# A change to a kernel

A Trainium2 kernel in Tile for eight cores. Each change is traced through the code before it is run; then its result is given, and at the end why.

## The inputs

From the reference program:

~~~python
kernel_name = 'mk_xattn_ffn_d1_seqx_r2_16bc8c'
~~~

The reference program's inputs, by name, type and shape, before any split over the cores:

~~~text
x: bfloat16 [4, 1024, 1024]
ctx_2048: bfloat16 [4, 1024, 1024]
L0_ffn_pweight: bfloat16 [1024, 1024, 4]
L0_ffn_nweight: bfloat16 [1024, 1024, 4]
L0_ffn_exps: bfloat16 [4]
L0_ffn_bexps: bfloat16 [4]
L0_ffn_mask_weight: bfloat16 [4]
L0_ffn_scale: bfloat16 [1]
L0_ffn_pbias: bfloat16 [1024, 4]
L0_ffn_nbias: bfloat16 [1024, 4]
L0_ffn_biasscale: bfloat16 [1]
~~~

## The kernel

This version passes the check below.

~~~python
from concourse import bass, mybir
from concourse.libnrt import CoreAddress, get_dma_mask_from_physical, logical_to_physical_core_id
BF = mybir.dt.bfloat16
F32 = mybir.dt.float32
ACT = mybir.ActivationFunctionType
ALU = mybir.AluOpType
ENG = mybir.EngineType
PSUM = bass.MemoryType.PSUM
EPS = 1e-5
MAGIC = 12582912.0
BIG = 1e30
L_MIN, L_MAX = 1e-18, 1e18
NJ = 4
NHP = 8
def input_shard_spec():
    batch = (("core_a", "core_b"), None, None)
    rows = (("core_a", "core_b", "hbm"), None, None)
    return {
        "x": batch,
        "ctx_2048": batch,
        "L0_ffn_pweight": rows,
        "L0_ffn_nweight": rows,
    }
def blocks_of(J):
    return [(2 * J + 1, 64, 64), (2 * J, 0, 128)] + [(t, 0, 128) for t in range(2 * J)]
def units_of(J):
    bl = blocks_of(J)
    if J == 0:
        return [[(hp, bl), (hp + 1, bl)] for hp in range(0, NHP, 2)]
    if J == 1:
        return [[(hp, bl)] for hp in range(NHP)]
    if J == 2:
        out = []
        for hp in range(0, NHP, 2):
            out += [[(hp, bl[:4])], [(hp, bl[4:]), (hp + 1, bl[:2])], [(hp + 1, bl[2:])]]
        return out
    return [u for hp in range(NHP) for u in ([(hp, bl[:4])], [(hp, bl[4:])])]
TUNE = {}
JORD = (0, 1, 2, 3)
DVE_MASK = (1, 2, 3)
class Plan:
    def __init__(self, rings, tune, lat=0.13, slack=0.1):
        self.tasks, self.of, self.marks, self.tune = [], {}, {}, tune
        self.rings = {k: [n, []] for k, n in rings.items()}
        self.lat, self.slack = lat, slack
    def add(self, key, eng, dur, fn, deps=(), takes=(), frees=(), marks=(), alts=None):
        if alts:
            eng = self.tune.get(("eng",) + key, eng)
            dur, run = alts[eng], fn
            fn = lambda: run(self.of[key]["eng"])
        kind = key if isinstance(key, str) or key[0] == "w" else key[:2]
        t = dict(key=key, eng=eng, dur=dur, fn=fn, deps=list(deps), takes=list(takes), frees=list(frees),
                 kind=kind, alts=alts, bias=self.tune.get(kind, 0.0))
        self.tasks.append(t)
        self.of[key] = t
        self.marks[key] = (key, dur)
        for k, off in marks:
            self.marks[k] = (key, off)
    def order(self):
        users = {t["key"]: [] for t in self.tasks}
        for t in self.tasks:
            for d in t["deps"]:
                users[self.marks[d][0]].append(t["key"])
        rank = {}
        def path(k):
            if k not in rank:
                rank[k] = 0.0
                rank[k] = self.of[k]["dur"] + max([self.lat + path(u) for u in users[k]], default=0.0)
            return rank[k]
        for t in self.tasks:
            path(t["key"])
        start, free, released, held = {}, {}, {}, {}
        out = []
        def ring_at(name, more):
            n, log = self.rings[name]
            i = len(log) + more - n
            return 0.0 if i < 0 else released.get((name, log[i]) if i < len(log) else None)
        def after_deps(t):
            at = 0.0
            for d in t["deps"]:
                k, off = self.marks[d]
                at = max(at, start[k] + off + (0.0 if self.of[k]["eng"] == t["eng"] else self.lat))
            return at
        def rings_for(t, at):
            picks, more = [], {}
            for names, label in t["takes"]:
                best = None
                for nm in names:
                    r = ring_at(nm, more.get(nm, 0))
                    if r is not None and (best is None or r < best[0] - 1e-9 and best[0] > at):
                        best = (r, nm)
                if best is None:
                    return None
                at = max(at, best[0])
                picks.append((best[1], label))
                more[best[1]] = more.get(best[1], 0) + 1
            return at, picks
        waits = {t["key"]: len(t["deps"]) for t in self.tasks}
        avail = [(t, 0.0) for t in self.tasks if not t["deps"]]
        while avail:
            per = {}
            for n, (t, at) in enumerate(avail):
                r = rings_for(t, at) if t["takes"] else (at, ())
                if r is not None:
                    a = max(r[0], free.get(t["eng"], 0.0))
                    per.setdefault(t["eng"], []).append((a, n, r[1], rank[t["key"]] + t["bias"]))
            assert per, [t["key"] for t, _ in avail]
            best = None
            for c in per.values():
                t0 = min(q[0] for q in c) + self.slack
                q = max((q for q in c if q[0] <= t0), key=lambda q: q[3])
                if best is None or q[0] < best[0]:
                    best = q
            a, n, picks, _ = best
            t = avail.pop(n)[0]
            for nm, label in picks:
                self.rings[nm][1].append(label)
                held[label] = nm
            start[t["key"]] = a
            free[t["eng"]] = a + t["dur"]
            for label in t["frees"]:
                released[held[label], label] = a + t["dur"] + self.lat
            out.append((a, t))
            for u in users[t["key"]]:
                waits[u] -= 1
                if not waits[u]:
                    avail.append((self.of[u], after_deps(self.of[u])))
        assert len(out) == len(self.tasks)
        self.held = held
        return out
def kernel(tc, ins, outs):
    nc = tc.nc
    x_d, ctx_d = ins["x"], ins["ctx_2048"]
    p_d, n_d = ins["L0_ffn_pweight"], ins["L0_ffn_nweight"]
    out_d = outs[0]
    group = [list(range(8))]
    par = nc.sync.partition_id() % 2
    gpar = nc.gpsimd.partition_id() % 2
    with (
        tc.sbuf_pool(name="keep", bufs=1) as keep,
        tc.sbuf_pool(name="stage", bufs=5) as stage,
        tc.sbuf_pool(name="work", bufs=2) as work,
        tc.sbuf_pool(name="small", bufs=4) as small,
        tc.tile_pool(name="ps_s", bufs=3, space=PSUM) as ps_s,
        tc.tile_pool(name="ps_o", bufs=1, space=PSUM) as ps_o,
        tc.tile_pool(name="ps_m", bufs=1, space=PSUM) as ps_m,
    ):
        ctx = [stage.tile([128, 1024], BF, name="ctx") for _ in range(8)]
        x = keep.tile([128, NJ, 1024], BF, name="x")
        v = keep.tile([128, 8, 16, 66], BF, name="v")
        kT = keep.tile([128, NHP, 1024], BF, name="kT")
        qT = keep.tile([128, NJ, NHP, 128], BF, name="qT")
        pn = keep.tile([128, 2, 4096], BF, name="pn")
        th = pn
        wsh = keep.tile([128, 8, 128], BF, name="wsh")
        wall = [keep.tile([128, 8, 4, 128], BF, name="wall%d" % g) for g in range(2)]
        pts = [keep.tile([128, 2, 1024], BF, name="pt%d" % i) for i in range(4)]
        pts0 = [keep.tile([128, 2, 256], BF, name="pz%d" % i) for i in range(NHP)]
        x1 = keep.tile([128, NJ, 1024], BF, name="x1")
        ev = [keep.tile([128, 2, 7, 512], BF, name="ev%d" % J) for J in range(NJ)]
        bias_b = keep.tile([128, 1024], BF, name="bias_b")
        inv = keep.tile([128, NJ, 16], F32, name="inv")
        safe = keep.tile([128, 8], BF, name="safe")
        safes = keep.tile([128, 8, 8], BF, name="safes")
        n_safe = keep.tile([128, 1], mybir.dt.int32, name="n_safe")
        x_rows = x_d[0].rearrange("(J p c) d -> c J p d", p=128, c=2)
        def load_x(J):
            nc.sync.dma_start(out=x[:, J, :], in_=x_rows[bass.ds(par, 1), J].rearrange("c p d -> p (c d)"))
        def load_ctx(t):
            nc.sync.dma_start(out=ctx[t][:], in_=ctx_d[0][128 * t : 128 * t + 128, :])
        def load_w(i, h):
            src = (p_d, n_d)[i].rearrange("o i n -> o (i n)")
            nc.sync.dma_start(out=pn[:, i, 2048 * h : 2048 * h + 2048], in_=src[:, 2048 * h : 2048 * h + 2048])
        def small_load(name, n):
            t = keep.tile([128, n], BF, name=name.lower())
            nc.scalar.dma_start(out=t[:], in_=ins["L0_ffn_" + name][:].unsqueeze(0).to_broadcast([128, n]))
            return t
        exps, bexps = small_load("exps", 4), small_load("bexps", 4)
        maskw = small_load("mask_weight", 4)
        scale, bscale = small_load("scale", 1), small_load("biasscale", 1)
        pb = keep.tile([128, 8, 4], BF, name="pb")
        nb = keep.tile([128, 8, 4], BF, name="nb")
        nc.scalar.dma_start(out=pb[:], in_=ins["L0_ffn_pbias"].rearrange("(p j) n -> p j n", j=8))
        nc.scalar.dma_start(out=nb[:], in_=ins["L0_ffn_nbias"].rearrange("(p j) n -> p j n", j=8))
        ident = keep.tile([128, 128], BF, name="ident")
        both = keep.tile([128, 2, 128], BF, name="both")
        step = keep.tile([128, 128], BF, name="step")
        eye2 = keep.tile([128, 2, 64], BF, name="eye2")
        past2 = keep.tile([128, 2, 64], BF, name="past2")
        past = keep.tile([128, 64], BF, name="past")
        mhalf = keep.tile([128, 1], F32, name="mhalf")
        ones = keep.tile([128, 128], BF, name="ones")
        warm = keep.tile([128, 1], F32, name="warm")
        def constants():
            nc.vector.memset(ident[:], 0.0)
            nc.vector.memset(both[:], 0.0)
            nc.vector.memset(mhalf[:], -0.5)
            nc.vector.memset(v[:, :, :, 64:66], 1.0)
            for pt in pts0 + pts:
                nc.vector.memset(pt[:, :, 0:64], 0.0)
            nc.vector.memset(ones[:], 1.0)
            nc.vector.memset(past2[:], 1.0)
            nc.scalar.activation(warm[:], mhalf[:], ACT.Exp)
            nc.gpsimd.affine_select(
                ident[:], ident[:], pattern=[[-1, 128]], compare_op=ALU.not_equal, fill=1.0, base=0,
                channel_multiplier=1,
            )
            for c in range(2):
                for h in range(2):
                    nc.gpsimd.affine_select(
                        both[64 * h : 64 * h + 64, c, :], both[64 * h : 64 * h + 64, c, :], pattern=[[-1, 128]],
                        compare_op=ALU.is_ge, fill=-BIG, base=c, channel_multiplier=2,
                    )
            for blk in range(2):
                nc.gpsimd.tensor_copy(eye2[0:64, blk, :], ident[0:64, 0:64])
                nc.gpsimd.tensor_copy(eye2[64:128, blk, :], ident[64:128, 64:128])
        def past_mask():
            for c in range(2):
                nc.gpsimd.affine_select(
                    past2[:, c, :], past2[:, c, :], pattern=[[2, 64]], compare_op=ALU.is_ge, fill=0.0, base=c,
                    channel_multiplier=-1,
                )
            nc.gpsimd.tensor_copy(past[:], past2[:, bass.ds(gpar, 1), :].rearrange("p c f -> p (c f)"))
        def mask_past(J, hp):
            d = pt_of[J, hp][:, :, 64:192].rearrange("p e (b j) -> p e b j", b=2)
            nc.vector.tensor_tensor(
                d, d, past[:].unsqueeze(1).unsqueeze(1).to_broadcast([128, 2, 2, 64]), op=ALU.mult
            )
        def parity_mask():
            nc.gpsimd.tensor_copy(step[:], both[:, bass.ds(gpar, 1), :].rearrange("p c f -> p (c f)"))
        def ln_stats(src):
            st = small.tile([128, 2, 6], F32, name="st")
            for k in range(2):
                nc.vector.bn_stats(st[:, k, :], src[:, 512 * k : 512 * k + 512])
            return ln_aggr(st)
        def ln_aggr(st):
            mv = small.tile([128, 2], F32, name="mv")
            nc.vector.bn_aggr(mv[:], st[:])
            return mv
        def ln_rs(mv):
            rs = small.tile([128, 1], F32, name="rs")
            nc.gpsimd.tensor_scalar(rs[:], mv[:, 1:2], EPS, 1.0, op0=ALU.add, op1=ALU.mult)
            nc.gpsimd.tensor_tensor(rs[:], rs[:], mhalf[:], op=ALU.pow)
            return mv, rs
        def ln_apply(src, dst, mv, rs):
            nc.vector.tensor_scalar(dst, src, mv[:, 0:1], rs[:], op0=ALU.subtract, op1=ALU.mult)
        def bank(key, dtype, n):
            pool, name = {"m": (ps_m, "misc"), "s": (ps_s, "s"), "o": (ps_o, "po")}[plan.held[key]]
            return pool.tile([128, n], dtype, name=name)
        live = {}
        def turn(key, src):
            live[key] = bank(key, BF, 1024)
            for i in range(8):
                nc.tensor.transpose(live[key][:, 128 * i : 128 * i + 128], src[:, 128 * i : 128 * i + 128], ident[:])
        def turned(key, dst, eng="DVE"):
            (nc.vector.tensor_copy if eng == "DVE" else nc.scalar.copy)(
                dst, live[key][:].rearrange("p (i f) -> p i f", i=8)
            )
        def copy_v(t, eng):
            dst, src = v[:, t, :, 0:64], ctx[t][:].rearrange("p (h d) -> p h d", d=64)
            if eng is nc.scalar:
                nc.scalar.copy(dst, src)
            else:
                eng.tensor_copy(dst, src)
        xn, xst = {}, {}
        def stats_x(J):
            xst[J] = ln_stats(x[:, J, :])
        def norm_x(J):
            xn[J] = work.tile([128, 1024], BF, name="xn")
            ln_apply(x[:, J, :], xn[J][:], *xst[J])
        pt_of, at_of, cols_of, po_of, exps_due = {}, {}, {}, {}, {}
        n_pt, at_of_hq = [0], {}
        def scores(J, unit, key):
            s = ps_s.tile([128, 2, 512], F32, name="s")
            c, due = 0, []
            for hp, blocks in unit:
                if (J, hp) not in pt_of:
                    if J:
                        pt_of[J, hp] = pts[n_pt[0] % len(pts)]
                        n_pt[0] += 1
                    else:
                        pt_of[J, hp] = pts0[hp]
                    at_of[J, hp], cols_of[J, hp] = 64, {}
                pt, at, c0 = pt_of[J, hp], at_of[J, hp], c
                mask = bool(blocks[0][1]) and J not in DVE_MASK
                if mask:
                    for e in range(2):
                        r = slice(64 * e, 64 * e + 64)
                        nc.tensor.matmul(
                            s[:, e, c : c + 128], step[r, :], eye2[r].rearrange("p b j -> p (b j)"),
                            start=c == 0, stop=False, skip_group_check=True,
                        )
                for t, q0, w in blocks:
                    for e in range(2):
                        r = slice(64 * e, 64 * e + 64)
                        nc.tensor.matmul(
                            s[:, e, c : c + w], kT[r, hp, 128 * t : 128 * t + 128], qT[r, J, hp, q0 : q0 + w],
                            start=c == 0 and not mask, stop=True, skip_group_check=True,
                        )
                    cols_of[J, hp][t] = at + (c - c0) - (128 - w)
                    c += w
                due.append((pt, at, s, c0, c))
                at_of[J, hp] = at + c - c0
            exps_due[key] = due
        def exps_of(key):
            for pt, at, s, c0, c in exps_due[key]:
                nc.scalar.activation(pt[:, :, at : at + c - c0], s[:, :, c0:c], ACT.Exp, scale=0.125)
        def values(J, hp):
            pt, cols, hq = pt_of[J, hp], cols_of[J, hp], hp // 2
            if hp % 2 == 0:
                po_of[J, hq] = ps_o.tile([128, 4, 65], F32, name="po")
            po = po_of[J, hq]
            order = list(range(2 * J + 2))
            for e in range(2):
                for i, t in enumerate(order):
                    nc.tensor.matmul(
                        po[:, 2 * (hp % 2) + e, :], pt[:, e, cols[t] : cols[t] + 128], v[:, t, 2 * hp + e, 0:65],
                        start=i == 0, stop=i == len(order) - 1,
                    )
        def attended(J, hq):
            po = po_of[J, hq]
            rl = inv[:, J, 4 * hq : 4 * hq + 4].unsqueeze(2)
            nc.vector.reciprocal(rl, po[:, :, 64:65])
            at_of_hq[J, hq] = at_sb = small.tile([128, 4, 64], BF, name="at_sb")
            nc.vector.tensor_tensor(at_sb[:], po[:, :, 0:64], rl.to_broadcast([128, 4, 64]), op=ALU.mult)
        def add_x(J, hq, eng):
            sl, at_sb = slice(256 * hq, 256 * hq + 256), at_of_hq[J, hq]
            eng.tensor_tensor(x1[:, J, sl], at_sb[:].rearrange("p h d -> p (h d)"), x[:, J, sl], op=ALU.add)
        cn = keep.tile([128, 4], F32, name="cn")
        diag = keep.tile([128, 4, 128], BF, name="diag")
        def prep_tanh():
            nc.scalar.activation(cn[:], maskw[:], ACT.Tanh, scale=0.5)
        def prep_cn():
            nc.gpsimd.tensor_scalar(cn[:], cn[:], 1.0, 0.25, op0=ALU.add, op1=ALU.mult)
            nc.gpsimd.tensor_tensor(cn[:], cn[:], exps[:], op=ALU.mult)
            nc.gpsimd.tensor_tensor(cn[:], cn[:], scale[:].to_broadcast([128, 4]), op=ALU.mult)
        def prep_diag():
            for n in range(4):
                nc.scalar.activation(diag[:, n, :], ident[:], ACT.Copy, scale=cn[:, n : n + 1])
        def tanh_w(i, q):
            sl = slice(1024 * q, 1024 * q + 1024)
            nc.scalar.activation(pn[:, i, sl], pn[:, i, sl], ACT.Tanh, scale=0.5)
        def soft_w(q, eng):
            sl = slice(1024 * q, 1024 * q + 1024)
            eng.tensor_tensor(pn[:, 0, sl], pn[:, 0, sl], pn[:, 1, sl], op=ALU.subtract)
        def build_w(g):
            wv = pn[:, 0, :].rearrange("p (i n) -> p i n", n=4)
            live["bw", g] = wp = bank(("bw", g), F32, 512)
            for k in range(4):
                ib = 4 * g + k
                for n in range(4):
                    nc.tensor.matmul(
                        wp[:, 128 * k : 128 * k + 128], wv[:, 128 * ib : 128 * ib + 128, n], diag[:, n, :],
                        start=n == 0, stop=n == 3,
                    )
        def built_w(g):
            nc.vector.tensor_copy(wsh[:, 4 * g : 4 * g + 4, :], live["bw", g][:].rearrange("p (k f) -> p k f", k=4))
        bias_t = {}
        def bias_sum():
            d = small.tile([128, 8, 4], F32, name="bd")
            nc.vector.tensor_tensor(d[:], pb[:], nb[:], op=ALU.subtract)
            nc.vector.tensor_tensor(d[:], d[:], bexps[:].unsqueeze(1).to_broadcast([128, 8, 4]), op=ALU.mult)
            r = small.tile([128, 8], F32, name="br")
            nc.vector.reduce_sum(r[:], d[:], axis=mybir.AxisListType.X)
            nc.vector.tensor_scalar(r[:], r[:], 1.0, -1.0, op0=ALU.min, op1=ALU.max)
            nc.vector.tensor_scalar(r[:], r[:], 15.0, MAGIC, op0=ALU.mult, op1=ALU.add)
            nc.vector.tensor_scalar(r[:], r[:], -MAGIC, 1.0 / 15.0, op0=ALU.add, op1=ALU.mult)
            rb = small.tile([128, 8], BF, name="brb")
            nc.vector.tensor_scalar(rb[:], r[:], bscale[:, 0:1], None, op0=ALU.mult)
            bias_t["rb"] = rb
        bias_row = nc.dram_tensor("bias_row", [1024], BF)
        def bias_put():
            nc.scalar.dma_start(out=bias_row[:].rearrange("(p j) -> p j", j=8), in_=bias_t["rb"][:])
        def bias_get():
            nc.scalar.dma_start(out=bias_b[:], in_=bias_row[:].unsqueeze(0).to_broadcast([128, 1024]))
        x1b, x2, x2T, x1cs, x1st = {}, {}, {}, {}, {}
        parts = (slice(0, 512), slice(512, 768), slice(768, 1024))
        def part_stats(J, k):
            if J not in x1cs:
                x1cs[J] = small.tile([128, 3, 6], F32, name="stx")
            nc.vector.bn_stats(x1cs[J][:, k, :], x1[:, J, parts[k]])
            if k == 2:
                x1st[J] = ln_aggr(x1cs[J])
        def ffn_bias(J):
            x1b[J] = work.tile([128, 1024], BF, name="x1b")
            nc.gpsimd.tensor_tensor(x1b[J][:], x1[:, J, :], bias_b[:], op=ALU.add)
        def ffn_norm(J):
            x2[J] = work.tile([128, 1024], BF, name="xn")
            ln_apply(x1[:, J, :], x2[J][:], *x1st[J])
        def ffn_turned(J):
            x2T[J] = work.tile([128, 8, 128], BF, name="x2T")
            turned(("T2", J), x2T[J][:])
        def chunks_of(J):
            return [(0, 4), (4, 8)] if J != JORD[-1] else [(0, 4), (4, 6), (6, 8)]
        def ffn_mm(J, h):
            live["F", J, h] = yp = bank(("F", J, h), F32, 512)
            a, b = chunks_of(J)[h]
            for ib in range(8):
                nc.tensor.matmul(
                    yp[:, 0 : 128 * (b - a)].rearrange("p (r f) -> p r f", r=b - a), x2T[J][:, ib, :],
                    wall[ib // 4][:, a:b, ib % 4, :], start=ib == 0, stop=ib == 7,
                )
        def ffn_out(J, h):
            a, b = chunks_of(J)[h]
            sl = slice(128 * a, 128 * b)
            nc.vector.tensor_tensor(x1[:, J, sl], live["F", J, h][:, 0 : 128 * (b - a)], x1b[J][:, sl], op=ALU.add)
        sems_of = {}
        for J in JORD:
            for h in range(len(chunks_of(J))):
                sems_of[J, h] = len(sems_of) + 2
        def ship(J, h):
            send(J, h, cc, cc.sems[sems_of[J, h]])
            store(J, h)
        def arrived(J, h):
            a, b = chunks_of(J)[h]
            return ev[J][:, a // 4, :, 128 * (a % 4) : 128 * (a % 4) + 128 * (b - a)]
        def send(J, h, cc, sem, entry=False):
            a, b = chunks_of(J)[h]
            for arm in tc.SwitchCoreId([ENG.Pool], n=128):
                r = arm.logical % 8
                base = arm.logical - r
                def phys(k):
                    return logical_to_physical_core_id(base + k, arm.node_id_4)
                if r == 0:
                    if entry:
                        cc.wait_entry_barrier(synchronizes=[arrived(J, h)])
                    inc = sum(get_dma_mask_from_physical(phys(k), phys(0)).bit_count() for k in range(1, 8))
                    cc.wait_inc(sem, inc, acquire=[arrived(J, h)])
                else:
                    to = CoreAddress.from_physical(phys(0))
                    cc.remote_dma(
                        arrived(J, h)[:, r - 1],
                        x1[:, J, 128 * a : 128 * b],
                        remote_sem=sem,
                        pid=to.pnc,
                        routing_id=to.rid,
                        dma_engine_mask=get_dma_mask_from_physical(phys(r), phys(0)),
                    )
        def store(J, h):
            a, b = chunks_of(J)[h]
            o = out_d.rearrange("b (J p c) d -> J p b c d", p=128, c=2)[J][:, :, :, 128 * a : 128 * b]
            two = b - a < 4
            def batch(q, b4):
                q.dma_start(out=o[:, b4], in_=arrived(J, h)[:, 2 * b4 - 1 : 2 * b4 + 1, :])
            for arm in tc.SwitchCoreId([ENG.SP], n=128):
                if arm.logical % 8 == 0:
                    nc.sync.dma_start(out=o[:, 0, 0], in_=x1[:, J, 128 * a : 128 * b])
                    nc.sync.dma_start(out=o[:, 0, 1], in_=arrived(J, h)[:, 0])
                    for b4 in (1,) if two else (1, 2, 3):
                        batch(nc.sync, b4)
            if two:
                for arm in tc.SwitchCoreId([ENG.Pool], n=128):
                    if arm.logical % 8 == 0:
                        for b4 in (2, 3):
                            batch(nc.gpsimd, b4)
        def count_safe():
            flat = inv[:].rearrange("p J h -> p (J h)")
            ge = small.tile([128, 64], F32, name="ge")
            nc.vector.tensor_scalar(ge[:], flat, 1.0 / L_MAX, None, op0=ALU.is_ge)
            le = small.tile([128, 64], F32, name="le")
            nc.vector.tensor_scalar(le[:], flat, 1.0 / L_MIN, None, op0=ALU.is_le)
            nc.vector.tensor_tensor(ge[:], ge[:], le[:], op=ALU.mult)
            one = small.tile([128, 1], F32, name="one")
            nc.vector.reduce_sum(one[:], ge[:], axis=mybir.AxisListType.X)
            nc.vector.tensor_copy(safe[:], one[:].to_broadcast([128, 8]))
        def share_safe():
            sem = cc.sems[2 + len(sems_of)]
            inc = cc.remote_dma_broadcast_einops(safes[:], safe[:], remote_sem=sem, repeat="R p i -> S p R i")
            cc.wait_inc(sem, inc, acquire=[safes[:]])
        def sum_safe():
            live["safe"] = tot = bank("safe", F32, 512)
            nc.tensor.matmul(
                tot[0:1, 0:64], ones[:, 0:1], safes[:].rearrange("p r i -> p (r i)"), start=True, stop=True
            )
        def total_safe():
            one = small.tile([128, 1], F32, name="one")
            nc.vector.reduce_sum(one[0:1, :], live["safe"][0:1, 0:64], axis=mybir.AxisListType.X)
            nc.vector.tensor_copy(n_safe[0:1, :], one[0:1, :])
        def allowed_keys():
            two = work.tile([128, 2, 512], BF, name="x1b")
            nc.gpsimd.memset(two[:], 1.0)
            for c in range(2):
                nc.gpsimd.affine_select(
                    two[:, c, 0:256], two[:, c, 0:256], pattern=[[-1, 256]], compare_op=ALU.is_ge, fill=0.0, base=c,
                    channel_multiplier=2,
                )
            m = work.tile([128, 2, 512], BF, name="xn")
            nc.gpsimd.tensor_copy(m[:, 0, 0:256], two[:, bass.ds(gpar, 1), 0:256].rearrange("p c f -> p (c f)"))
            nc.vector.tensor_scalar(m[:, 1, 0:256], m[:, 0, 0:256], 3e38, -3e38, op0=ALU.mult, op1=ALU.add)
            return m
        def exact_attention(J, m):
            nk = 256 * (J + 1)
            for h in range(16):
                hp, r = h // 2, slice(64 * (h % 2), 64 * (h % 2) + 64)
                s = ps_s.tile([128, 1024], F32, name="s")
                for k in range(0, nk, 512):
                    w = min(512, nk - k)
                    nc.tensor.matmul(s[:, k : k + w], qT[r, J, hp, :], kT[r, hp, k : k + w], start=True, stop=True)
                nc.vector.tensor_tensor(s[:, nk - 256 : nk], s[:, nk - 256 : nk], m[:, 0, 0:256], op=ALU.mult)
                nc.vector.tensor_tensor(s[:, nk - 256 : nk], s[:, nk - 256 : nk], m[:, 1, 0:256], op=ALU.add)
                top = small.tile([128, 1], F32, name="top")
                nc.vector.reduce_max(top[:], s[:, 0:nk], axis=mybir.AxisListType.X)
                nc.vector.tensor_scalar(top[:], top[:], -0.125, None, op0=ALU.mult)
                p = work.tile([128, 1024], BF, name="x1b")
                l = small.tile([128, 1], F32, name="l")
                nc.scalar.activation(p[:, 0:nk], s[:, 0:nk], ACT.Exp, bias=top[:], scale=0.125, accum_out=l[:])
                tp = ps_m.tile([128, 1024], BF, name="misc")
                for t in range(2 * J + 2):
                    nc.tensor.transpose(tp[:, 128 * t : 128 * t + 128], p[:, 128 * t : 128 * t + 128], ident[:])
                pT = work.tile([128, 8, 128], BF, name="x2T")
                nc.vector.tensor_copy(pT[:].rearrange("p t q -> p (t q)")[:, 0:nk], tp[:, 0:nk])
                po = ps_o.tile([128, 64], F32, name="po")
                for t in range(2 * J + 2):
                    nc.tensor.matmul(po[:], pT[:, t, :], v[:, t, h, 0:64], start=t == 0, stop=t == 2 * J + 1)
                nc.vector.reciprocal(l[:], l[:])
                sl = slice(64 * h, 64 * h + 64)
                nc.vector.scalar_tensor_tensor(x1[:, J, sl], po[:], l[:], x[:, J, sl], op0=ALU.mult, op1=ALU.add)
        def exact_ffn(J, cc):
            st = small.tile([128, 2, 6], F32, name="st")
            for k in range(2):
                nc.vector.bn_stats(st[:, k, :], x1[:, J, 512 * k : 512 * k + 512])
            x1st[J] = ln_rs(ln_aggr(st))
            ffn_bias(J)
            ffn_norm(J)
            plan.held.update({("T2", J): "m", ("F", J, 0): "m", ("F", J, 1): "m"})
            turn(("T2", J), x2[J][:])
            ffn_turned(J)
            for h in range(len(chunks_of(J))):
                plan.held["F", J, h] = "m"
                ffn_mm(J, h)
                ffn_out(J, h)
                send(J, h, cc, cc.sems[sems_of[J, h] - 2], entry=J == 0 and h == 0)
                store(J, h)
        def gather_w(g):
            inc = cc.remote_dma_broadcast_einops(
                wall[g][:], wsh[:, 4 * g : 4 * g + 4, :], remote_sem=cc.sems[g], repeat="R p i o -> S p R i o"
            )
            cc.wait_inc(cc.sems[g], inc, acquire=[wall[g][:]])
        rings = {"s": 3, "o": 1, "m": 1, "pt": 4, "xn": 2, "x1b": 2, "x2T": 2}
        plan = Plan(rings, TUNE, slack=TUNE.get("slack", 0.1))
        add = plan.add
        loads = [("c", 0), ("x", 0), ("c", 1), ("w", 0, 0), ("w", 1, 0), ("x", 1), ("c", 2), ("c", 3), ("w", 0, 1),
                 ("w", 1, 1), ("x", 2), ("c", 4), ("c", 5), ("x", 3), ("c", 6), ("c", 7)]
        add("power", "DMA", 2.8, lambda: None)
        for key in loads:
            deps = ["power"]
            if key[0] == "c":
                t = key[1]
                if t >= 5:
                    deps += [("cv", t - 5), ("Tc", t - 5)]
                fn = lambda t=t: load_ctx(t)
            elif key[0] == "x":
                fn = lambda J=key[1]: load_x(J)
            else:
                fn = lambda i=key[1], h=key[2]: load_w(i, h)
            add(key, "DMA", 1.46 if key[0] == "w" else 0.73, fn, deps)
        add("small", "DMA2", 9.5, lambda: None)
        add("ident", "Pool", 2.6, lambda: None)
        add("masks", "Pool", 2.6, parity_mask, ["ident"])
        add("past", "Pool", 0.7, past_mask, ["masks"])
        add("prep_tanh", "ACT", 0.1, prep_tanh, ["small"])
        add("prep_cn", "Pool", 0.6, prep_cn, ["prep_tanh"])
        add("prep_diag", "ACT", 0.8, prep_diag, ["prep_cn"])
        add("bias_sum", "DVE", 1.4, bias_sum, ["small"])
        add("bias_put", "ACT", 0.1, bias_put, ["bias_sum"])
        add("bias_get", "ACT", 0.1, bias_get, ["bias_put"])
        add("bias", "DMA3", 5.0, lambda: None, ["bias_get"])
        nc_eng = {"ACT": nc.scalar, "Pool": nc.gpsimd, "DVE": nc.vector}
        for t in range(8):
            add(("cv", t), "ACT" if t < 2 else "Pool", 0.95, lambda e, t=t: copy_v(t, nc_eng[e]), [("c", t)],
                alts={"ACT": 0.95, "Pool": 0.98, "DVE": 0.36})
            add(("Tc", t), "PE", 1.06 if t < 2 else 0.6, lambda t=t: turn(("Tc", t), ctx[t][:]), [("c", t), "ident"],
                takes=[(("m", "s"), ("Tc", t))])
            add(("Kc", t), "DVE", 0.6, lambda e, t=t: turned(("Tc", t), kT[:, :, 128 * t : 128 * t + 128], e),
                [("Tc", t)], frees=[("Tc", t)], alts={"DVE": 0.6, "ACT": 0.93})
        for J in range(NJ):
            add(("st", J), "DVE", 1.35, lambda J=J: stats_x(J), [("x", J)])
            add(("rs", J), "Pool", 0.8, lambda J=J: xst.__setitem__(J, ln_rs(xst[J])), [("st", J)])
            add(("xn", J), "DVE", 0.46, lambda J=J: norm_x(J), [("rs", J)], takes=[(("xn",), ("xn", J))])
            add(("Tx", J), "PE", 0.6 if J else 1.06, lambda J=J: turn(("Tx", J), xn[J][:]), [("xn", J), "ident"],
                takes=[(("m", "s"), ("Tx", J))], frees=[("xn", J)])
            add(("Qx", J), "DVE", 0.6, lambda e, J=J: turned(("Tx", J), qT[:, J], e), [("Tx", J)],
                frees=[("Tx", J)], alts={"DVE": 0.6, "ACT": 0.93})
        def unit_pe(u, J):
            return sum(0.066 * (len(bl) - (0.5 if bl[0][1] else 0) + (bl[0][1] > 0 and J not in DVE_MASK)) for _, bl in u)
        def unit_act(u):
            return sum(0.06 + 1.667e-3 * sum(w for _, _, w in bl) for _, bl in u)
        seen, chain = set(), []
        for n_J, J in enumerate(JORD):
            units = units_of(J)
            done = {}
            for i in range(0, len(units), 2):
                pair = units[i : i + 2]
                key = ("S", J, i)
                deps = [("Qx", J), "masks"] + [("Kc", t) for t in range(2 * J + 2)] + chain[-1:]
                takes = [(("s",), ("s", J, i + k)) for k in range(len(pair))]
                for u in pair:
                    for hp, _ in u:
                        if J and (J, hp) not in seen:
                            seen.add((J, hp))
                            takes.append((("pt",), ("pt", J, hp)))
                d = [unit_pe(u, J) for u in pair]
                add(key, "PE", sum(d) + 0.25,
                    lambda J=J, i=i, pair=pair: [scores(J, u, (J, i + k)) for k, u in enumerate(pair)],
                    deps, takes=takes, marks=[(("u", J, i), d[0] + 0.12)])
                for k, u in enumerate(pair):
                    add(("E", J, i + k), "ACT", unit_act(u), lambda J=J, n=i + k: exps_of((J, n)),
                        [key if k else ("u", J, i)] + ([("E", J, i + k - 1)] if i + k else []),
                        frees=[("s", J, i + k)])
                    for hp, bl in u:
                        done.setdefault(hp, []).append(("E", J, i + k))
                        if J in DVE_MASK and bl[0][1]:
                            add(("M", J, hp), "DVE", 0.24, lambda J=J, hp=hp: mask_past(J, hp),
                                [("E", J, i + k), "past"])
                            done[hp].append(("M", J, hp))
                chain.append(key)
            for hp in range(NHP):
                hq = hp // 2
                add(("V", J, hp), "PE", 0.066 * (2 * J + 2) + 0.05, lambda J=J, hp=hp: values(J, hp),
                    done[hp] + [("cv", t) for t in range(2 * J + 2)]
                    + ([("V", J, hp - 1)] if hp else [("V", JORD[n_J - 1], 7)] if n_J else []),
                    takes=[] if hp % 2 else [(("o",), ("o", J, hq))], frees=[("pt", J, hp)] if J else [])
                if hp % 2:
                    add(("N", J, hq), "DVE", 0.6, lambda J=J, hq=hq: attended(J, hq), [("V", J, hp)],
                        frees=[("o", J, hq)])
                    add(("A", J, hq), "DVE", 0.25, lambda e, J=J, hq=hq: add_x(J, hq, nc_eng[e]), [("N", J, hq)],
                        alts={"DVE": 0.25, "Pool": 0.7})
        for q in range(4):
            for i in range(2):
                add(("tw", i, q), "ACT", 0.9, lambda i=i, q=q: tanh_w(i, q), [("w", i, q // 2)])
            add(("sw", q), "DVE", 0.63, lambda e, q=q: soft_w(q, nc_eng[e]), [("tw", 0, q), ("tw", 1, q)],
                alts={"DVE": 0.63, "Pool": 2.2})
        for g in range(2):
            add(("bw", g), "PE", 1.15, lambda g=g: build_w(g), [("sw", 2 * g), ("sw", 2 * g + 1), "prep_diag"],
                takes=[(("m", "s"), ("bw", g))])
            add(("wc", g), "DVE", 0.6, lambda g=g: built_w(g), [("bw", g)], frees=[("bw", g)])
            add(("gi", g), "Pool", 0.2, lambda g=g: gather_w(g), [("wc", g)] + ([("gi", 0)] if g else []))
            add(("ga", g), "GATHER", 4.8, lambda: None, [("gi", g)])
        last_f, last_w = [], []
        for J in JORD:
            add(("p", J, 0), "DVE", 0.62, lambda J=J: part_stats(J, 0), [("A", J, 0), ("A", J, 1)])
            add(("p", J, 1), "DVE", 0.33, lambda J=J: part_stats(J, 1), [("A", J, 2), ("p", J, 0)])
            add(("p", J, 2), "DVE", 0.45, lambda J=J: part_stats(J, 2), [("A", J, 3), ("p", J, 1)])
            add(("rs2", J), "Pool", 0.8, lambda J=J: x1st.__setitem__(J, ln_rs(x1st[J])), [("p", J, 2)])
            add(("xb", J), "Pool", 2.15, lambda J=J: ffn_bias(J), ["bias", ("rs2", J)],
                takes=[(("x1b",), ("x1b", J))])
            add(("n2", J), "DVE", 0.46, lambda J=J: ffn_norm(J), [("rs2", J)], takes=[(("xn",), ("x2", J))])
            add(("T2", J), "PE", 0.6, lambda J=J: turn(("T2", J), x2[J][:]), [("n2", J)],
                takes=[(("m", "s"), ("T2", J))], frees=[("x2", J)])
            add(("C2", J), "DVE", 0.6, lambda J=J: ffn_turned(J), [("T2", J)], takes=[(("x2T",), ("x2T", J))],
                frees=[("T2", J)])
            nh = len(chunks_of(J))
            for h in range(nh):
                w = (chunks_of(J)[h][1] - chunks_of(J)[h][0]) / 4
                add(("F", J, h), "PE", 2.15 * w, lambda J=J, h=h: ffn_mm(J, h),
                    [("C2", J), ("ga", 0), ("ga", 1)] + last_f, takes=[(("m", "s"), ("F", J, h))],
                    frees=[("x2T", J)] if h == nh - 1 else [])
                add(("Y", J, h), "DVE", 0.68 * w, lambda J=J, h=h: ffn_out(J, h), [("F", J, h), ("xb", J)],
                    frees=[("F", J, h)] + ([("x1b", J)] if h == nh - 1 else []))
                add(("sh", J, h), "Pool", 0.4, lambda J=J, h=h: ship(J, h), [("Y", J, h)])
                add(("fly", J, h), "FLY", 0.0, lambda: None, [("sh", J, h)], marks=[(("in", J, h), 3.3)])
                add(("wr", J, h), "WR", (2.95 if w == 1 else 1.5) + (1.7 if J == JORD[-1] and h == nh - 1 else 0.0), lambda: None, [("in", J, h)] + last_w)
                last_f, last_w = [("F", J, h)], [("wr", J, h)]
        add("count_safe", "DVE", 0.6, count_safe, [("N", JORD[-1], 3)])
        add("share_safe", "Pool", 0.2, share_safe, ["count_safe"])
        add("fly_safe", "FLY", 3.0, lambda: None, ["share_safe"])
        add("sum_safe", "PE", 0.1, sum_safe, ["fly_safe"], takes=[(("m", "s"), "safe")])
        add("total_safe", "DVE", 0.2, total_safe, ["sum_safe"], frees=["safe"])
        shared = [w[:] for w in wall] + [e[:] for e in ev] + [safes[:]]
        with (
            tc.collective(replica_groups=group, shared_outs=shared, sems=3 + len(sems_of)) as cc,
            tc.manual_schedule(),
        ):
            constants()
            for _, t in plan.order():
                t["fn"]()
        total = nc.values_load(n_safe[0:1, 0:1], min_val=0, max_val=65536 * 8)
        with tc.If(total < 65536 * 8):
            with tc.collective(replica_groups=group, shared_outs=[e[:] for e in ev], sems=len(sems_of)) as cc:
                m = allowed_keys()
                for J in range(NJ):
                    exact_attention(J, m)
                    exact_ffn(J, cc)
~~~

## The check

Each version is built for the chip and then run in the instruction-level simulator with its race detector on. The run must end, and the outputs must be finite and agree with the reference within bounds. A version can fail by a data race, a semaphore race, a deadlock, NaN or inf, wrong values, a read of memory that it has not written, or a refusal by the build. The simulator fills memory that was never written with NaN and refuses most reads of bytes that still belong to an earlier tile. Tile gives a tile its slot at its first write; tiles of one tag take their slots in the order in which the code first writes them, while other ready work may be reordered; a deadlock over slots is found when the kernel is built.

## Change 1, to the kernel above

~~~diff
--- before.py
+++ after.py
@@ -38,6 +38,7 @@
 TUNE = {}
 JORD = (0, 1, 2, 3)
 DVE_MASK = (1, 2, 3)
+PAIRED = (2, 3)
 class Plan:
     def __init__(self, rings, tune, lat=0.13, slack=0.1):
         self.tasks, self.of, self.marks, self.tune = [], {}, {}, tune
@@ -50,7 +51,7 @@
             fn = lambda: run(self.of[key]["eng"])
         kind = key if isinstance(key, str) or key[0] == "w" else key[:2]
         t = dict(key=key, eng=eng, dur=dur, fn=fn, deps=list(deps), takes=list(takes), frees=list(frees),
-                 kind=kind, alts=alts, bias=self.tune.get(kind, 0.0))
+                 kind=kind, alts=alts, bias=self.tune.get(kind, 0.0) + (self.tune.get(key, 0.0) if key != kind else 0.0))
         self.tasks.append(t)
         self.of[key] = t
         self.marks[key] = (key, dur)
@@ -136,6 +137,7 @@
     group = [list(range(8))]
     par = nc.sync.partition_id() % 2
     gpar = nc.gpsimd.partition_id() % 2
+    vpar = nc.vector.partition_id() % 2
     with (
         tc.sbuf_pool(name="keep", bufs=1) as keep,
         tc.sbuf_pool(name="stage", bufs=5) as stage,
@@ -145,10 +147,10 @@
         tc.tile_pool(name="ps_o", bufs=1, space=PSUM) as ps_o,
         tc.tile_pool(name="ps_m", bufs=1, space=PSUM) as ps_m,
     ):
-        ctx = [stage.tile([128, 1024], BF, name="ctx") for _ in range(8)]
+        ctx = [stage.tile([128, 1024], BF, name="ctx") for _ in range(8 + len(PAIRED))]
         x = keep.tile([128, NJ, 1024], BF, name="x")
         v = keep.tile([128, 8, 16, 66], BF, name="v")
-        kT = keep.tile([128, NHP, 1024], BF, name="kT")
+        kT = [keep.tile([128, 2, NHP, 128], BF, name="kT%d" % i) for i in range(4)]
         qT = keep.tile([128, NJ, NHP, 128], BF, name="qT")
         pn = keep.tile([128, 2, 4096], BF, name="pn")
         th = pn
@@ -168,6 +170,11 @@
             nc.sync.dma_start(out=x[:, J, :], in_=x_rows[bass.ds(par, 1), J].rearrange("c p d -> p (c d)"))
         def load_ctx(t):
             nc.sync.dma_start(out=ctx[t][:], in_=ctx_d[0][128 * t : 128 * t + 128, :])
+        ctx_rows = ctx_d[0].rearrange("(i c p) d -> c i p d", p=128, c=2)
+        def load_own(n):
+            nc.sync.dma_start(
+                out=ctx[8 + n][:], in_=ctx_rows[bass.ds(par, 1), PAIRED[n]].rearrange("c p d -> p (c d)")
+            )
         def load_w(i, h):
             src = (p_d, n_d)[i].rearrange("o i n -> o (i n)")
             nc.sync.dma_start(out=pn[:, i, 2048 * h : 2048 * h + 2048], in_=src[:, 2048 * h : 2048 * h + 2048])
@@ -294,7 +301,7 @@
                     for e in range(2):
                         r = slice(64 * e, 64 * e + 64)
                         nc.tensor.matmul(
-                            s[:, e, c : c + w], kT[r, hp, 128 * t : 128 * t + 128], qT[r, J, hp, q0 : q0 + w],
+                            s[:, e, c : c + w], kT[t // 2][r, t % 2, hp, :], qT[r, J, hp, q0 : q0 + w],
                             start=c == 0 and not mask, stop=True, skip_group_check=True,
                         )
                     cols_of[J, hp][t] = at + (c - c0) - (128 - w)
@@ -411,6 +418,19 @@
         def ship(J, h):
             send(J, h, cc, cc.sems[sems_of[J, h]])
             store(J, h)
+        def swap_keys(n, i):
+            sem = cc.sems[3 + len(sems_of) + n]
+            for arm in tc.SwitchCoreId([ENG.Pool], n=128):
+                r = arm.logical % 8
+                def phys(k):
+                    return logical_to_physical_core_id(arm.logical - r + k, arm.node_id_4)
+                to = CoreAddress.from_physical(phys(r ^ 1))
+                mine, other = kT[i][:, r % 2], kT[i][:, 1 - r % 2]
+                cc.remote_dma(
+                    mine, mine, remote_sem=sem, pid=to.pnc, routing_id=to.rid,
+                    dma_engine_mask=get_dma_mask_from_physical(phys(r), phys(r ^ 1)),
+                )
+                cc.wait_inc(sem, get_dma_mask_from_physical(phys(r ^ 1), phys(r)).bit_count(), acquire=[other])
         def arrived(J, h):
             a, b = chunks_of(J)[h]
             return ev[J][:, a // 4, :, 128 * (a % 4) : 128 * (a % 4) + 128 * (b - a)]
@@ -493,9 +513,10 @@
             for h in range(16):
                 hp, r = h // 2, slice(64 * (h % 2), 64 * (h % 2) + 64)
                 s = ps_s.tile([128, 1024], F32, name="s")
-                for k in range(0, nk, 512):
-                    w = min(512, nk - k)
-                    nc.tensor.matmul(s[:, k : k + w], qT[r, J, hp, :], kT[r, hp, k : k + w], start=True, stop=True)
+                for t in range(2 * J + 2):
+                    nc.tensor.matmul(
+                        s[:, 128 * t : 128 * t + 128], qT[r, J, hp, :], kT[t // 2][r, t % 2, hp, :], start=True, stop=True
+                    )
                 nc.vector.tensor_tensor(s[:, nk - 256 : nk], s[:, nk - 256 : nk], m[:, 0, 0:256], op=ALU.mult)
                 nc.vector.tensor_tensor(s[:, nk - 256 : nk], s[:, nk - 256 : nk], m[:, 1, 0:256], op=ALU.add)
                 top = small.tile([128, 1], F32, name="top")
@@ -547,13 +568,17 @@
             if key[0] == "c":
                 t = key[1]
                 if t >= 5:
-                    deps += [("cv", t - 5), ("Tc", t - 5)]
+                    deps += [("cv", t - 5)] + ([("Tc", t - 5)] if (t - 5) // 2 not in PAIRED else [])
                 fn = lambda t=t: load_ctx(t)
             elif key[0] == "x":
                 fn = lambda J=key[1]: load_x(J)
             else:
                 fn = lambda i=key[1], h=key[2]: load_w(i, h)
             add(key, "DMA", 1.46 if key[0] == "w" else 0.73, fn, deps)
+        for n in range(len(PAIRED)):
+            t = 3 + n
+            add(("k", n), "DMA", 0.73, lambda n=n: load_own(n),
+                ["power", ("cv", t)] + ([("Tc", t)] if t // 2 not in PAIRED else []))
         add("small", "DMA2", 9.5, lambda: None)
         add("ident", "Pool", 2.6, lambda: None)
         add("masks", "Pool", 2.6, parity_mask, ["ident"])
@@ -569,10 +594,19 @@
         for t in range(8):
             add(("cv", t), "ACT" if t < 2 else "Pool", 0.95, lambda e, t=t: copy_v(t, nc_eng[e]), [("c", t)],
                 alts={"ACT": 0.95, "Pool": 0.98, "DVE": 0.36})
-            add(("Tc", t), "PE", 1.06 if t < 2 else 0.6, lambda t=t: turn(("Tc", t), ctx[t][:]), [("c", t), "ident"],
-                takes=[(("m", "s"), ("Tc", t))])
-            add(("Kc", t), "DVE", 0.6, lambda e, t=t: turned(("Tc", t), kT[:, :, 128 * t : 128 * t + 128], e),
-                [("Tc", t)], frees=[("Tc", t)], alts={"DVE": 0.6, "ACT": 0.93})
+            if t // 2 not in PAIRED:
+                add(("Tc", t), "PE", 1.06 if t < 2 else 0.6, lambda t=t: turn(("Tc", t), ctx[t][:]),
+                    [("c", t), "ident"], takes=[(("m", "s"), ("Tc", t))])
+                add(("Kc", t), "DVE", 0.6, lambda e, t=t: turned(("Tc", t), kT[t // 2][:, t % 2], e), [("Tc", t)],
+                    frees=[("Tc", t)], alts={"DVE": 0.6, "ACT": 0.93})
+        for n, i in enumerate(PAIRED):
+            add(("Tk", n), "PE", 0.6, lambda n=n: turn(("Tk", n), ctx[8 + n][:]), [("k", n), "ident"],
+                takes=[(("m", "s"), ("Tk", n))])
+            add(("Kk", n), "DVE", 0.6,
+                lambda n=n, i=i: turned(("Tk", n), kT[i][:, bass.ds(vpar, 1)].rearrange("p c h f -> p (c h) f")),
+                [("Tk", n)], frees=[("Tk", n)])
+            add(("sk", n), "Pool", 0.4, lambda n=n, i=i: swap_keys(n, i), [("Kk", n)])
+            add(("kin", i), "FLY", 3.2, lambda: None, [("sk", n)])
         for J in range(NJ):
             add(("st", J), "DVE", 1.35, lambda J=J: stats_x(J), [("x", J)])
             add(("rs", J), "Pool", 0.8, lambda J=J: xst.__setitem__(J, ln_rs(xst[J])), [("st", J)])
@@ -585,19 +619,21 @@
             return sum(0.066 * (len(bl) - (0.5 if bl[0][1] else 0) + (bl[0][1] > 0 and J not in DVE_MASK)) for _, bl in u)
         def unit_act(u):
             return sum(0.06 + 1.667e-3 * sum(w for _, _, w in bl) for _, bl in u)
-        seen, chain = set(), []
+        seen, chain, first_e, pt_users = set(), [], [], []
         for n_J, J in enumerate(JORD):
             units = units_of(J)
             done = {}
             for i in range(0, len(units), 2):
                 pair = units[i : i + 2]
                 key = ("S", J, i)
-                deps = [("Qx", J), "masks"] + [("Kc", t) for t in range(2 * J + 2)] + chain[-1:]
+                deps = [("Qx", J), "masks"] + [("Kc", t) if t // 2 not in PAIRED else ("kin", t // 2) for t in range(2 * J + 2)] + chain[-1:] + first_e[-1:]
                 takes = [(("s",), ("s", J, i + k)) for k in range(len(pair))]
                 for u in pair:
                     for hp, _ in u:
                         if J and (J, hp) not in seen:
                             seen.add((J, hp))
+                            pt_users.append(("V", J, hp))
+                            deps += pt_users[-5:-4]
                             takes.append((("pt",), ("pt", J, hp)))
                 d = [unit_pe(u, J) for u in pair]
                 add(key, "PE", sum(d) + 0.25,
@@ -614,11 +650,12 @@
                                 [("E", J, i + k), "past"])
                             done[hp].append(("M", J, hp))
                 chain.append(key)
+                first_e.append(("E", J, i))
             for hp in range(NHP):
                 hq = hp // 2
                 add(("V", J, hp), "PE", 0.066 * (2 * J + 2) + 0.05, lambda J=J, hp=hp: values(J, hp),
                     done[hp] + [("cv", t) for t in range(2 * J + 2)]
-                    + ([("V", J, hp - 1)] if hp else [("V", JORD[n_J - 1], 7)] if n_J else []),
+                    + ([("V", J, hp - 1)] if hp % 2 else [("N", J, hq - 1)] if hp else [("N", JORD[n_J - 1], 3)] if n_J else []),
                     takes=[] if hp % 2 else [(("o",), ("o", J, hq))], frees=[("pt", J, hp)] if J else [])
                 if hp % 2:
                     add(("N", J, hq), "DVE", 0.6, lambda J=J, hq=hq: attended(J, hq), [("V", J, hp)],
@@ -666,9 +703,9 @@
         add("fly_safe", "FLY", 3.0, lambda: None, ["share_safe"])
         add("sum_safe", "PE", 0.1, sum_safe, ["fly_safe"], takes=[(("m", "s"), "safe")])
         add("total_safe", "DVE", 0.2, total_safe, ["sum_safe"], frees=["safe"])
-        shared = [w[:] for w in wall] + [e[:] for e in ev] + [safes[:]]
+        shared = [w[:] for w in wall] + [e[:] for e in ev] + [safes[:]] + [kT[i][:] for i in PAIRED]
         with (
-            tc.collective(replica_groups=group, shared_outs=shared, sems=3 + len(sems_of)) as cc,
+            tc.collective(replica_groups=group, shared_outs=shared, sems=3 + len(sems_of) + len(PAIRED)) as cc,
             tc.manual_schedule(),
         ):
             constants()
~~~

### Trace

1. Diff inventory, in order.
- `PAIRED = (2, 3)`, and a per-key term added to `bias`; `TUNE` is empty.
- `vpar`, a DVE register value.
- `ctx` goes from 8 to 10 tiles over the same 5 `stage` slots.
- `kT` becomes four tiles `[128, 2, NHP, 128]`.
- `load_own` is new and runs on SP; `scores` takes a new `kT` index.
- `swap_keys` uses Pool, semaphores 12 and 13, and kT2 and kT3.
- `exact_attention` uses 128-column matmuls.
- Load dependencies change; `k`, `Tk`, `Kk`, `sk` and `kin` tasks are added.
- Dependencies of `S` and `V` change; `shared` gains kT2 and kT3; `sems` grows by 2.

2. Space. Old kT took 8 × 1024 × 2 = 16384 bytes per partition. Each new tile takes 2 × 8 × 128 × 2 = 4096 bytes, and four make 16384. `stage` keeps 5 slots. No growth.

3. Plan bias. `self.tune.get(key, 0.0)` with an empty dict gives 0, and every key is a string or tuple. Closed.

4. Own rows. `"(i c p) d -> c i p d"` maps row 256i + 128c + p, so parity c loads key tile t = 2i + c. Parity 0 loads tiles 4 and 6, parity 1 loads 5 and 7. `turned` writes `kT[i][:, bass.ds(vpar, 1)]`, a view [128, 8, 128] from a PSUM bf16 source of the same shape. `scores` reads `kT[t // 2][r, t % 2, hp, :]`: t = 5 reads kT2 half 1, t = 0 reads kT0 half 0, t = 7 reads kT3 half 1. The halves agree. DVE reads one PSUM input and writes SBUF, which is legal.

5. Do both cores of a pair hold the same context? The `batch` spec shards over `core_a` and `core_b` only, and `rows` adds `hbm`. Partners r and r ^ 1 already split x rows by `par`, so they share a batch. Normalisation does not touch ctx, so the partner's transposed tile is exactly the missing one.

6. ctx slots. Can a sixth tile be first written with all five slots held? c5 waits on cv0 and Tc0, c6 on cv1 and Tc1, c7 on cv2 and Tc2. k0 waits on cv3 and Tc3 (3 // 2 = 1, not paired). k1 waits on cv4 alone, because tile 4 no longer has a `Tc`. Each new load is tied to the complete set of readers of a distinct earlier tile, whatever order SP picks. `order()` emits a task only after its dependencies, so those readers are already in the program. At most five tiles are live.

7. Is a removed reader still needed? c4 to c7 lose `Tc` and `Kc`. Their other reader, `copy_v`, remains and feeds `V`. The four removed key tiles are replaced by Tk0 and Tk1, plus two arrivals.

8. Swap addressing. For r = 3, `mine` is kT[i][:, 1], and the target is core 2 at that same address, which is core 2's `other`. Core 2 sends half 0 to core 3's `other`. In each core DVE writes only half r % 2 and the remote write lands in half 1 - r % 2, so the bytes are disjoint. Tile may take the dynamic DVE write as the whole tile. It precedes `sk` in program order, so that only adds waits: the remote DMA reads after Kk.

9. Semaphores. `len(sems_of)` is 3 × 2 + 3 = 9. Gathers use 0 and 1, ships 2 to 10, safe 11, swaps 12 and 13; the count is 3 + 9 + 2 = 14. Each swap semaphore has one sender and one transfer. The waiter counts the bits of `get_dma_mask_from_physical(phys(r ^ 1), phys(r))`, the sender's own mask expression with its ends named. No other increment can fill the count; the Trainium skill requires the full increment before data is taken as landed.

10. May the partner's write arrive before this core is ready? `swap_keys` calls no `wait_entry_barrier`. The fallback's senders with r != 0 call none either, and only the pure receiver does, so the printed lines show the explicit call used by a core that only receives. Here every core sends. kT2 and kT3 are listed in `shared`, and nothing touches them before the collective. `other` has no local access before `wait_inc(..., acquire=[other])`. No printed conflict remains, although the internals of the ready signal are not printed.

11. First reads of the arrival. S at J = 2 needs tiles 0 to 5: Kc0 to Kc3 and `("kin", 2)` twice. The duplicate is counted twice in `waits` and appears twice in `users`, so the two decrements balance. At J = 3 it also takes `("kin", 3)`. `kin` follows `sk`, so scores are emitted after the acquire, and Tile orders PE behind it. J = 0 and J = 1 touch only kT0 and kT1.

12. Pool blocking. Each `sk` sends first, then waits. All cores follow one plan, so the swap, gather and ship order is identical everywhere. With core 0 waiting in a ship, its peers reach that ship after the same earlier swaps and send without waiting. No cycle of waits forms. `sk` needs Kk, Tk and k, all emitted earlier.

13. `pt_users[-5:-4]`. After appending user m, index -5 is user m - 4, matching `pts[n_pt % 4]`. The first four users give an empty slice. At J = 1, i = 4 adds hp 4 and 5 and depends on V(1,0) and V(1,1), whose scores were S(1,0). At J = 2, S(2,0) starts hp 0 and 1 and waits on V(1,4) and V(1,5). Those depend on earlier scores and on no later ones, so no cycle.

14. `first_e` and `V`. S waits for E(J, i) of the previous pair, which depends on the mark inside that S; acyclic. Even hp waits on N(J, hq - 1), which depends on V(J, hp - 1), so PE order over the single `po` slot stays. For hp = 0 it is N of the previous J, hq 3. Closed by the chain through N.

15. PSUM in `exact_attention`. Each 128-column matmul is a complete group with `start=True, stop=True`. The Trainium skill's PSUM page says the first-matmul flag clears bits, not data, so neighbouring columns of the bank keep their scores. Columns up to 1023 fit [128, 1024] fp32, and no 128-column piece crosses a 512-column bank edge.

16. Weighing. Shapes, halves, slot counts, semaphore counts and dependency graph all close. The riskiest access is the partner's write into kT2 and kT3 while DVE writes the other half of the same shared tile. It closes by the disjoint halves `mine` and `other` and by `acquire=[other]` before the scores. What remains is builder handling of a locally written shared output, which the printed lines do not count against it. The forecast is a pass.

Verdict before the run: it passes the check (chance of passing: 76 in 100).

### Result

The version deadlocked.

~~~text
concourse.bass_interp.DeadlockException: Deadlock detected!
Tile at_sb_844 (needed by I-845, InstTensorTensor from kernel.py::332) is waiting for a slot of tag 'at_sb' (without tag= or offset=, a tile's tag is its name) of pool 'small' (bufs=4); all of that tag's slots are held by at_sb_419, at_sb_439, at_sb_732, at_sb_798.
Tile po_847 (needed by I-848, InstMatmult from kernel.py::323) is waiting for a slot of tag 'po' (without tag= or offset=, a tile's tag is its name) of pool 'ps_o' (bufs=1); all of that tag's slots are held by po_803.
If the tiles on a line above must be live at the same time, raise bufs= for their tag or give some of them another tag.
Core 0, ins I-846, InstTensorTensor from kernel.py::352 deadlocked waiting for instruction I-845, InstTensorTensor from kernel.py::332 to start in instruction I-846
Core 0, ins I-849, InstMatmult from kernel.py::323 deadlocked waiting for instruction I-848, InstMatmult from kernel.py::323 to start in instruction I-849
Core 0, ins I-850, InstMatmult from kernel.py::323 deadlocked waiting for instruction I-849, InstMatmult from kernel.py::323 to start in instruction I-850
Core 0, ins I-855, InstMatmult from kernel.py::323 deadlocked waiting for instruction I-851, InstMatmult from concourse/kernels/
~~~

## Trying a fix

Line 332 is the write of `at_sb` in `attended`; line 323 is the matmul in `values`. I-845 wants a fifth `at_sb` while 419, 439, 732 and 798 hold all four slots, so po_803, likely its operand, stays held and po_847 waits. The next Vector instruction, I-846 at line 352 in `soft_w`, waits behind it; the message is then cut. An `at_sb` is released by `add_x`, task A, also on Vector. `rings` has no entry for it: A depends on N, but no later N depends on A, so `order()` may place five N before the first A. The changed task graph, likely its new `S` and `V` dependencies, reordered Vector. The plan must therefore count four slots: N takes one, A frees it. A larger `bufs` would leave the order unbounded. `mv` and `rs` have at most one live tile per J.

~~~diff
--- before.py
+++ after.py
@@ -558,5 +558,5 @@
             )
             cc.wait_inc(cc.sems[g], inc, acquire=[wall[g][:]])
-        rings = {"s": 3, "o": 1, "m": 1, "pt": 4, "xn": 2, "x1b": 2, "x2T": 2}
+        rings = {"s": 3, "o": 1, "m": 1, "pt": 4, "xn": 2, "x1b": 2, "x2T": 2, "at": 4}
         plan = Plan(rings, TUNE, slack=TUNE.get("slack", 0.1))
         add = plan.add
@@ -660,7 +660,7 @@
                 if hp % 2:
                     add(("N", J, hq), "DVE", 0.6, lambda J=J, hq=hq: attended(J, hq), [("V", J, hp)],
-                        frees=[("o", J, hq)])
+                        takes=[(("at",), ("at", J, hq))], frees=[("o", J, hq)])
                     add(("A", J, hq), "DVE", 0.25, lambda e, J=J, hq=hq: add_x(J, hq, nc_eng[e]), [("N", J, hq)],
-                        alts={"DVE": 0.25, "Pool": 0.7})
+                        frees=[("at", J, hq)], alts={"DVE": 0.25, "Pool": 0.7})
         for q in range(4):
             for i in range(2):
~~~

`ring_at` returns None until the tile four places back has its A emitted, so every slot reused by N is released earlier in program order. A needs only its own N, so the plan cannot run dry through this ring. No buffer grows. The new order keeps all dependencies and the other rings. What remains is whatever the deadlock hid: the pairwise key exchange into `kT`, its ready signal and its two semaphores. A pass is more likely than not. Chance of passing: 77 in 100.

The patched version passed the check.

The run confirms that the order now fits the four `at_sb` slots and that the key exchange passes; the patched version was not run on a chip. The patch cures the fault: N waits in the plan for the A four places back. It gives up only further run-ahead of N, and waits for that A even where a later one has freed a slot. The ring's 4 is written apart from `bufs=4`, and it must never be larger than `bufs`.

## Why change 1 failed

The rule comes from the code and the message: under `tc.manual_schedule()` the emitted order stands on each engine, and a slot frees only after its tile's last access, here the read in `add_x`. At least one of the adds that would free a held slot must therefore be emitted before the write that needs it.

The new edges act through `rank`. Even `values` now wait on `("N", J, hq - 1)`, so the rank of N carries the V and N tasks that follow. The rank of A does not carry them; it carries only its own path through the statistics and the feed-forward tasks. `max(..., key=lambda q: q[3])` can then likely take N over a waiting A on DVE.

The kernel before the change has no `at` ring either. There `values` followed the previous `values`, so the rank of N held no later V, and the resulting order happened to fit four slots. Nothing in the plan enforced it.

On a chip. The build stops while the instructions are being ordered, so no program exists and nothing reaches a chip.

The trace in hindsight. In step 14 the edges are acyclic and the PE order over `po` does stay, but its conclusion "Closed by the chain through N." went too far. It tested the new edges for cycles in the dependency graph and for `po`. It did not ask what making N a predecessor of V does to `rank`, nor which slots N holds. No step visited `small`; step 2 counted the bytes of kT and the slots of `stage` only. Step 16 repeated the error when it said that slot counts "all close". The access it named as the riskiest, the partner's write, stays in the patched version, which passes.

The printed code showed the gap. `rings` lists s, o, m, pt, xn, x1b and x2T, but no entry for `at_sb`, while `attended` allocates it with four slots and `add_x` reads it in a separate task. With the printed durations, `order()` could be run to count N tasks ahead of A.

Step 12 treated `cc.wait_inc` as holding Pool. By default it executes nothing and binds later users of the `acquire=` buffers; its finding of no swap cycle survives.

To carry over. When a change adds dependencies to a list scheduler that ranks tasks by longest path, check every rotating tag whose writer and last reader are separate tasks: one without a ring in the plan can be overrun once later writers outrank the readers of earlier tiles.
